# A change to a kernel

A Trainium2 kernel in raw Bass. Each change is traced through the code before it is run; then its result is given, and at the end why.

## The inputs

From the reference program:

~~~python
kernel_name = 'mk_xattn_ffn_d2_seqx_r8_9e6200'
~~~

The reference program's inputs, by name, type and shape:

~~~text
x: float32 [16, 256, 128]
ctx_512: float32 [16, 64, 64]
L0_xattn_Wk: float32 [128, 128]
L0_xattn_bk: float32 [128]
L0_xattn_Wq: float32 [128, 128]
L0_xattn_bq: float32 [128]
L0_xattn_Wv: float32 [128, 128]
L0_xattn_bv: float32 [128]
L0_xattn_Wck: float32 [64, 128]
L0_xattn_bck: float32 [128]
L0_xattn_Wcq: float32 [128, 128]
L0_xattn_bcq: float32 [128]
L0_xattn_Wcv: float32 [64, 128]
L0_xattn_bcv: float32 [128]
L0_xattn_Wp: float32 [128, 128]
L0_xattn_bp: float32 [128]
L0_ffn_w1_w: float32 [512, 128]
L0_ffn_w1_s: float32 [512]
L0_ffn_w2_w: float32 [512, 128]
L0_ffn_w2_s: float32 [512]
L0_ffn_h1_w: float32 [512, 512]
L0_ffn_h1_s: float32 [512]
L0_ffn_h2_w: float32 [512, 512]
L0_ffn_h2_s: float32 [512]
L0_ffn_w3_w: float32 [128, 512]
L0_ffn_w3_s: float32 [128]
L1_xattn_ln1_g: float32 [128]
L1_xattn_ln1_b: float32 [128]
L1_xattn_ln2_g: float32 [128]
L1_xattn_ln2_b: float32 [128]
L1_xattn_a1_wq: float32 [16, 128, 32]
L1_xattn_a1_wk: float32 [16, 128, 32]
L1_xattn_a1_wv: float32 [16, 128, 32]
L1_xattn_a1_li1_w: float32 [512, 128]
L1_xattn_a1_li1_b: float32 [128]
L1_xattn_a1_lnx_g: float32 [128]
L1_xattn_a1_lnx_b: float32 [128]
L1_xattn_a1_lny_g: float32 [128]
L1_xattn_a1_lny_b: float32 [128]
L1_xattn_a1_ln3_g: float32 [128]
L1_xattn_a1_ln3_b: float32 [128]
L1_xattn_a1_li2_w: float32 [128, 512]
L1_xattn_a1_li2_b: float32 [512]
L1_xattn_a1_li3_w: float32 [512, 128]
L1_xattn_a1_li3_b: float32 [128]
L1_xattn_a2_wq: float32 [16, 128, 32]
L1_xattn_a2_wk: float32 [16, 64, 32]
L1_xattn_a2_wv: float32 [16, 64, 32]
L1_xattn_a2_li1_w: float32 [512, 128]
L1_xattn_a2_li1_b: float32 [128]
L1_xattn_a2_lnx_g: float32 [128]
L1_xattn_a2_lnx_b: float32 [128]
L1_xattn_a2_lny_g: float32 [64]
L1_xattn_a2_lny_b: float32 [64]
L1_xattn_a2_ln3_g: float32 [128]
L1_xattn_a2_ln3_b: float32 [128]
L1_xattn_a2_li2_w: float32 [128, 512]
L1_xattn_a2_li2_b: float32 [512]
L1_xattn_a2_li3_w: float32 [512, 128]
L1_xattn_a2_li3_b: float32 [128]
L1_ffn_gate_w: float32 [8, 128]
L1_ffn_gate_b: float32 [8]
L1_ffn_w1: float32 [8, 128, 512]
L1_ffn_b1: float32 [8, 512]
L1_ffn_w2: float32 [8, 512, 128]
L1_ffn_b2: float32 [8, 128]
~~~

## The kernel

This version passes the check below. Parts that the changes do not touch are left out, as marked.

~~~python
from contextlib import ExitStack, contextmanager
import numpy as np
import concourse.bass as bass
from concourse import mybir
from concourse.alu_op_type import AluOpType as ALU
F32 = mybir.dt.float32
F16 = mybir.dt.float16
BF16 = mybir.dt.bfloat16
U32 = mybir.dt.uint32
I32 = mybir.dt.int32
ACT = mybir.ActivationFunctionType
X = mybir.AxisListType.X
P = 128
B, T, C, CC, TC = 16, 256, 128, 64, 64
TILES = B * T // P
# ... lines 16 to 19 left out
EPS = 1e-5
# ... lines 21 to 26 left out
class Prog:
    def __init__(self, nc, ctx, io):
        self.nc, self.ctx, self.io = nc, ctx, io
        self.turn = 0
# ... lines 31 to 38 left out
        before = self.nc.snapshot_sems()
# ... lines 40 to 53 left out
def constants(pr):
    nc = pr.nc
    pr.ident = pr.sb("ident", [P, P])
    pr.ident16 = pr.sb("ident16", [P, P], F16)
    pr.identb = pr.sb("identb", [P, P], BF16)
    pr.hide_later = pr.sb("hide_later", [P, 4, P], BF16)
    pr.quadrant = pr.sb("quadrant", [P, 4])
    pr.pow_half = pr.sb("pow_half", [P, 8])
    pr.pow_one = pr.sb("pow_one", [P, 8])
    pr.ones = pr.sb("ones", [P, P])
# ... lines 64 to 69 left out
    nc.gpsimd.memset(pr.ones[:, :], 1.0).then_inc(s, 1)
    nc.gpsimd.wait_ge(s, 7)
    for m in (pr.ident, pr.ident16, pr.identb):
        nc.gpsimd.affine_select(out=m[:, :], in_=m[:, :], compare_op=ALU.not_equal, fill=1.0, base=0,
                                pattern=[[-1, P]], channel_multiplier=1).then_inc(s, 1)
    nc.gpsimd.affine_select(out=pr.hide_later[:, :, :], in_=pr.hide_later[:, :, :], compare_op=ALU.is_ge,
                            fill=NEG, base=0, pattern=[[0, 4], [-1, P]], channel_multiplier=1).then_inc(s, 1)
    nc.gpsimd.wait_ge(s, 11)
    pr.first = pr.sb("first", [P, 8])
    nc.scalar.wait_ge(s, 7)
    nc.scalar.activation(pr.first[:, :], pr.pow_one[:, :], ACT.Exp)
    sq = pr.ctx.enter_context(nc.semaphore("const_q"))
    nc.vector.memset(pr.quadrant[:, :], 0.0).then_inc(sq, 1)
    nc.vector.wait_ge(sq, 1)
    for j in range(4):
# ... lines 85 to 92 stand in the diff
        self.rstd = pr.sb(name + "_rstd", [P, tiles], F32, mem)
        self.pow_half, self.pow_one = pr.pow_half, pr.pow_one
        self.stats_done, self.aggr_done = pr.sem(name + "_stats"), pr.sem(name + "_aggr")
        self.var_ready, self.rstd_ready = pr.sem(name + "_var"), pr.sem(name + "_rstd")
        self.pow_done = pr.sem(name + "_pow")
    def vector_stats(self, n, src, rows=P):
        v, tiles = self.nc.vector, self.tiles
        mv = self.mv[0:rows]
        for t in range(tiles):
            inst = v.bn_stats(self.stat[0:rows, t, :], src[:, t, :])
        inst.then_inc(self.stats_done, 1)
        v.wait_ge(self.stats_done, n + 1)
# ... lines 105 to 116 stand in the diff
            return
        g.tensor_tensor(tmp[:, 1, :], tmp[:, 0, :], minus, ALU.pow)
        g.tensor_tensor(r, tmp[:, 0, :], half, ALU.pow).then_inc(self.pow_done, 1)
        g.wait_ge(self.pow_done, 4 * n + 1)
        g.tensor_tensor(tmp[:, 2, :], mv[:, :, 1], tmp[:, 1, :], ALU.mult).then_inc(self.pow_done, 1)
        g.wait_ge(self.pow_done, 4 * n + 2)
        g.tensor_scalar(tmp[:, 2, :], tmp[:, 2, :], EPS, None, ALU.add).then_inc(self.pow_done, 1)
        g.wait_ge(self.pow_done, 4 * n + 3)
        g.tensor_tensor(tmp[:, 1, :], tmp[:, 2, :], half, ALU.pow).then_inc(self.pow_done, 1)
        g.wait_ge(self.pow_done, 4 * n + 4)
        g.tensor_tensor(r, r, tmp[:, 1, :], ALU.mult).then_inc(self.rstd_ready, 1)
    def vector_normalise(self, n, out, src, rows=P):
        v = self.nc.vector
        v.wait_ge(self.rstd_ready, n + 1)
        for t in range(self.tiles):
            inst = v.tensor_scalar(out[:, t, :], src[:, t, :], self.mv[0:rows, t, 0:1],
                                   self.rstd[0:rows, t:t + 1], ALU.subtract, ALU.mult)
        return inst
class Weights:
    def __init__(self, pr, mem, tag):
        self.pr, self.mem, self.tag, self.tiles, self.loads = pr, mem, tag, {}, []
        self.sem = pr.sem(tag + "_w")
    def add(self, name, shape, *pairs):
        m = self.tiles[name] = self.pr.sb(f"{self.tag}_w_{name}", shape, F32, self.mem)
        self.loads += [(m[...] if part is None else part(m), source) for part, source in pairs]
    def start(self):
        for to, source in self.loads:
# ... lines 144 to 146 left out
    def __getitem__(self, name):
        return self.tiles[name]
class Ring:
    def __init__(self, size):
        self.size, self.uses, self.place, self.drain = size, [], {}, {}
        self.drained = {"a": 0, "v": 0}
# ... lines 153 to 164 left out
def l0_attention(pr, mem, ffn, meanwhile):
    nc, io, psum = pr.nc, pr.io, pr.psum
    D, G, W = 8, 4, 32
    NM = 3 * D
    SCALE = 1.0 / float(np.sqrt(D))
    U, M, NV = 10, 8, 5
# ... lines 171 to 197 left out
    nm = pr.sb("a_nm", [P, 2, 4, 2, G], F16, mem)
# ... lines 199 to 221 left out
    ln = LayerNorm(pr, "aln", 2, mem)
# ... lines 223 to 227 left out
    den_ready, y_scaled, y_summed, x_done = (pr.sem("a_" + x) for x in ("den_ready", "y_scaled", "y_summed", "x_done"))
    SLOT = {"z": -28, "q0": -20, "q1": -16, "v": -15, "k": -14, "qk0": -24, "kc": -13, "ck": -23, "cv": -13,
            "qk1": -22, "nm": -3, "e0": 12, "e1": 14, "e2": 16, "e3": 18, "e4": 20}
    MAXIMA = {m: m - 12 for m in range(M)}
    FIRST, LAST = -4, B + 1
    def batches(n, u, slots):
        pairs = [(part, *divmod(U * n + u - slot, U)) for part, slot in slots.items()]
        return [(part, batch) for part, batch, rest in pairs if rest == 0 and 0 <= batch < B]
    def projections(n, u):
        return batches(n, u, SLOT)
    DRAIN = {"z": "a", "qk0": "v", "qk1": "v", "ck": "v", "v": "v", "cv": "v", "q0": "a", "q1": "a", "k": "a",
             "kc": "a", "nm": "a", "e0": "v", "e1": "v", "e2": "v", "e3": "a", "e4": "v"}
    ring = Ring(2)
    for n in range(FIRST, LAST + 1):
        for u in range(U):
# ... lines 243 to 255 left out
    def tensor_projection(use):
# ... lines 257 to 278 left out
        elif kind in ("q0", "q1"):
# ... lines 280 to 297 left out
        elif kind == "nm":
            nc.tensor.wait_ge(max_done, M * (n + 1))
            for t in range(2):
                inst = nc.tensor.transpose(bank.bitcast(F16)[0:W, t * P:t * P + P],
                                           nm[:, t, :, :, :].rearrange("p j s g -> p (j s g)"), pr.ident16[:, :])
# ... lines 303 to 331 left out
    def tensor_scores(n, u):
# ... lines 333 to 335 left out
        if n or u:
            nc.tensor.wait_ge(exp_done, U * n + u)
# ... lines 338 to 391 left out
    def tensor_values(n, g):
        if g < G:
            unit = U * n + 2 * g
# ... lines 395 to 407 left out
        else:
            unit = U * n + 8
# ... lines 410 to 418 left out
    def tensor_program():
        for n in range(FIRST, LAST + 1):
            for u in range(U):
                if 0 <= n < B:
# ... lines 423 to 425 left out
                if u in (3, 5, 7, 9) and 0 <= n < B:
                    tensor_values(n, u // 2 - 1)
                if u == 1 and 0 <= n - 1 < B:
# ... lines 429 to 440 left out
    def vector_max(n, m):
# ... lines 442 to 444 left out
        if m == 0 and n:
            nc.vector.wait_ge(pro_full, ring.full(("nm", n - 1)))
        if kind == "late":
            out, groups = nm[:, 1, pe, 0, 2 * pair:2 * pair + 2], 2
        elif kind == "early":
            out, groups = nm[:, 0, pe, 0, :], 4
        else:
            for t in range(2):
                inst = nc.vector.tensor_reduce(
                    nm[:, t, pe, 1, :], psum[:, 2:4, t * T:t * T + T].rearrange("p i (a b) -> p i a b", a=G), X,
# ... lines 455 to 488 left out
    def vector_epilogue(n, k, bank):
# ... lines 490 to 505 left out
        else:
# ... lines 507 to 510 left out
            nc.vector.tensor_tensor(dst, dst, res[:, :, :], ALU.add).then_inc(x_done, 1)
    def vector_program():
        for n in range(FIRST, LAST + 1):
            for u in range(U):
# ... lines 515 to 521 left out
                if n == B - 1 and u in (2, 5):
                    ffn.vector_normed(0, u // 5)
                if n == B and u in (2, 5):
                    ffn.vector_normed(1, u // 5)
    def scalar_projection(use):
# ... lines 527 to 532 left out
        elif kind in ("q0", "q1"):
# ... lines 534 to 541 left out
        elif kind == "nm":
# ... lines 543 to 553 left out
    def freed(unit):
        n, u = divmod(unit - 5, U)
        return NV * n + min(u // 2, 4) + 1
    def scalar_scores(n, u):
        unit = U * n + u
# ... lines 559 to 569 left out
    def scalar_program():
        for n in range(FIRST, LAST + 1):
            for u in range(U):
                if 0 <= n < B:
# ... lines 574 to 604 left out
    def gpsimd_select(n, u):
        unit = U * n + u
# ... lines 607 to 610 left out
    def gpsimd_program():
        for n in range(FIRST, LAST + 1):
            for u in range(U):
                if u < 8 and 0 <= n < B:
                    gpsimd_select(n, u)
                for _, batch in batches(n, u, {0: -33}):
                    ln.gpsimd_rstd(batch)
                for _, batch in batches(n, u, {0: -24}):
# ... lines 619 to 623 left out
                if n >= B - 1 and u == 3 and n <= B:
                    ffn.ln.gpsimd_rstd(n - B + 1)
    def sync_program():
        for n in range(B):
            nc.sync.wait_ge(pro_a, ring.drain[("nm", n)][1])
# ... lines 629 to 637 left out
class FirstFfn:
    def __init__(self, pr, mem):
        self.nc, self.io, self.x = pr.nc, pr.io, pr.x
        w = self.w = Weights(pr, mem, "f")
        for name in ("w1_s", "w2_s", "h1_s", "h2_s"):
            w.add(name, [P, K4], (None, pr.io["L0_ffn_" + name]))
        w.add("w3_s", [P, C], (None, pr.io["L0_ffn_w3_s"].partition_broadcast(P)))
        self.start = w.start
        self.shapes = {"w1_w": [P, HID], "w2_w": [P, HID], "h1_w": [P, K4, HID], "h2_w": [P, K4, HID], "w3_w": [P, K4, C]}
        self.parts = {x: [pr.sb(f"f_{x}{half}", shape, F16, mem) for half in "hl"] for x, shape in self.shapes.items()}
        self.z = [pr.sb(f"f_z{i}", [P, 4, C], F32, mem) for i in range(2)]
        self.ln = LayerNorm(pr, "f_ln", 4, mem)
        self.high, self.low, self.z_ready, self.pro_full = (
            pr.sem("f_" + x) for x in ("high", "low", "z", "pro_full"))
        self.pieces = [("w1_w", None), ("w2_w", None), *(("h1_w", k) for k in range(K4)),
                       *(("h2_w", k) for k in range(K4)), ("w3_w", None)]
    def stage(self, mem):
        self.w.mem = mem
# ... lines 656 to 667 left out
    def vector_normed(self, n, k):
        tokens = self.x[:, 4 * n:4 * n + 4, :]
        if k == 0:
            self.ln.vector_stats(n, tokens)
        else:
            if n >= 2:
                self.nc.vector.wait_ge(self.pro_full, n - 1)
            self.ln.vector_normalise(n, self.z[n % 2], tokens).then_inc(self.z_ready, 1)
def l0_ffn(pr, mem, early, after, meanwhile):
    nc, psum = pr.nc, pr.psum
    w, parts, z, ln, z_ready, pro_full = early.w, early.parts, early.z, early.ln, early.z_ready, early.pro_full
# ... lines 679 to 682 left out
    spare = [pr.xo[:, 4 * i:4 * i + 4, :].rearrange("p t c -> p (t c)") for i in range(7)]
    gate, whole, zT, res = spare[0:2], spare[2:4], [], pr.xo[:, 24:28, :]
# ... lines 685 to 689 left out
    after.later_memory(mem, early.free_tiles(), [m[:, :, :].bitcast(F32) for two in hT for m in two])
# ... lines 691 to 699 left out
    after.tokens_done, after.sums_free, after.done = added, y_out, LAST
    def next_slot(n, slot):
        s = SLOTS * (n - NB) + slot - 1
        return s if after.FIRST <= s <= LAST else None
# ... lines 704 to 753 left out
        to = slice(t * P, t * P + P)
# ... lines 755 to 762 left out
    def tensor_program():
        for n in range(-1, NB + 1):
            for slot in range(SLOTS):
# ... lines 766 to 773 left out
                if next_slot(n, slot) is not None:
                    after.tensor_slot(next_slot(n, slot))
# ... lines 776 to 792 left out
    def vector_closing(n):
        tokens = pr.x[:, 4 * n:4 * n + 4, :]
# ... lines 795 to 800 left out
        nc.vector.tensor_tensor(tokens, tokens, res[:, :, :], ALU.add).then_inc(added, 1)
    def vector_program():
        for n in range(-1, NB + 1):
            for slot in range(SLOTS):
# ... lines 805 to 822 left out
                if next_slot(n, slot) is not None:
                    after.vector_slot(next_slot(n, slot))
# ... lines 825 to 841 left out
    def scalar_program():
        for n in range(-1, NB + 1):
            for slot in range(SLOTS):
# ... lines 845 to 851 left out
                if next_slot(n, slot) is not None:
                    after.scalar_slot(next_slot(n, slot))
    def gpsimd_program():
        for i in range(3):
            after.gpsimd_split(i)
        for n in range(2, NB):
            ln.gpsimd_rstd(n)
        for s in range(after.FIRST, LAST + 1):
            after.gpsimd_slot(s)
    pr.fence()
    meanwhile()
    after.vector_prepare()
# ... lines 864 to 867 left out
def mha_weights(pr, mem, tag, pre, norm):
# ... lines 869 to 871 left out
    for name, rows in (("wq", C), ("wk", ck), ("wv", ck)):
        w.add(name, [rows, HID], (None, q(f"{pre}_{name}")))
    w.add("li1", [P, K4, C], (None, q(pre + "_li1_w")))
    for name, source, rows in (("gx", "lnx_g", C), ("bx", "lnx_b", C), ("gy", "lny_g", ck), ("by", "lny_b", ck)):
        w.add(name, [rows, 1], (None, q(f"{pre}_{source}").unsqueeze(1)))
# ... lines 877 to 879 left out
def mha_ffn_weights(pr, mem, tag, pre):
    w = Weights(pr, mem, tag)
    q = lambda x: pr.io[f"L1_xattn_{pre}_{x}"]
# ... lines 883 to 888 left out
def mha_ffn(pr, mem, tag, w, dst, meanwhile, after=None, routing=None):
    nc, psum, src = pr.nc, pr.psum, pr.xo
# ... lines 891 to 896 left out
    ln = LayerNorm(pr, tag + "_ln", 4, mem)
    z_ready, pro_full, zT_ready = (pr.sem(f"{tag}_{x}") for x in ("z", "pro_full", "zT"))
    full, act_done, y_full, y_out, added = (pr.sem(f"{tag}_{x}") for x in ("full", "act", "y_full", "y_out", "added"))
# ... lines 900 to 905 left out
    if after:
        after.tokens_done, after.banks_free, after.banks_free_at, after.done = added, act_done, 4 * NB, -2
    def next_slot(n, slot):
        s = SLOTS * (n - NB) + slot - 5
        return s if after and after.FIRST <= s <= after.done else None
    def tensor_program():
        for n in range(-1, LAST + 1):
            for slot in range(SLOTS):
# ... lines 914 to 921 left out
                if next_slot(n, slot) is not None:
                    after.tensor_slot(next_slot(n, slot))
# ... lines 924 to 940 left out
        bank, to = psum[:, 4, :], slice(t * P, t * P + P)
# ... lines 942 to 950 left out
    def vector_closing(n):
        tokens = dst[:, 4 * n:4 * n + 4, :]
# ... lines 953 to 958 left out
        if routing:
            routing.vector_tokens(n, tokens, res[:, :, :])
        else:
            nc.vector.tensor_tensor(tokens, tokens, res[:, :, :], ALU.add).then_inc(added, 1)
    def vector_normed(n, k):
        tokens = src[:, 4 * n:4 * n + 4, :]
        if k == 0:
            ln.vector_stats(n, tokens)
        else:
            if n >= 2:
                nc.vector.wait_ge(pro_full, n - 1)
            ln.vector_normalise(n, z[n % 2], tokens).then_inc(z_ready, 1)
    def vector_next(n, slots):
        for slot in slots:
            if next_slot(n, slot) is not None:
# ... lines 974 to 979 stand in the diff
                routing.vector_first(n - 3)
            if 0 <= n + 2 < NB:
                vector_normed(n + 2, 0)
            if routed(n - 2):
                routing.vector_normed(n - 2, 1)
            if routed(n - 3):
                routing.vector_second(n - 3)
            vector_next(n, (0,))
            if n == NB:
                vector_closing(n - 1)
            vector_next(n, (1,))
            if 0 <= n + 2 < NB:
                vector_normed(n + 2, 1)
            vector_next(n, (2,))
            if n == 0 and routing:
                routing.vector_prepare()
# ... lines 996 to 1004 left out
    def scalar_program():
        for n in range(-1, LAST + 1):
            for slot in range(SLOTS):
# ... lines 1008 to 1015 left out
                if next_slot(n, slot) is not None:
                    after.scalar_slot(next_slot(n, slot))
                if slot == 3 and routed(n - 2):
                    routing.scalar_turn(n - 2)
    def gpsimd_program():
        for n in range(-2, LAST + 1):
# ... lines 1022 to 1024 left out
                ln.gpsimd_rstd(n + 2)
            if n == 0 and routing:
                routing.gpsimd_prepare()
            if n == 0 and after:
                for i in range(3):
                    after.gpsimd_split(i)
            for slot in range(SLOTS):
                if next_slot(n, slot) is not None:
                    after.gpsimd_slot(next_slot(n, slot))
            if routed(n - 3):
                routing.gpsimd_send(n - 3)
    def sync_program():
        for n in range(NB):
            routing.sync_store(n)
        for p in range(3):
# ... lines 1040 to 1047 stand in the diff
    gpsimd_program()
    if routing:
        sync_program()
class SelfAttention:
    U, G, D = 8, 4, 32
    SLOT = {"nm": -1, "z": -17, "q0": -16, "k0": -15, "q1": -14, "k1": -13, "v0": -12, "v1": -11, "o": 22}
    FIRST_MAX, FIRST, LAST = -9, -34, 8 * (B - 1) + 24
    SCALE = float(D) ** -0.5
    def __init__(self, pr, mem, tag, w):
        self.pr, self.nc, self.w, self.tag = pr, pr.nc, w, tag
        G, H2 = self.G, range(3)
        sb = lambda name, shape, dt=F32: pr.sb(f"{tag}_{name}", shape, dt, mem)
        self.z = [sb(f"z{i}", [P, 2, C]) for i in range(2)]
        self.zi = sb("zi", [P, 2, C])
        self.zT = [sb("zTx", [P, T]), sb("zTy", [P, T])]
        self.zTh = [sb("zTxh", [P, T], F16), sb("zTyh", [P, T], F16)]
        self.zTl = [sb("zTxl", [P, T], F16), sb("zTyl", [P, T], F16)]
        self.halves = {x: [sb(f"{x}{half}", [P, HID], F16) for half in "hl"] for x in ("wq", "wk", "wv")}
        self.QT = [[sb(f"QT{half}{i}", [P, G, T], F16) for half in "hl"] for i in H2]
        self.KT = [[sb(f"KT{half}{i}", [P, G, T], F16) for half in "hl"] for i in H2]
        self.V = [sb(f"V{i}", [P, 2, HID]) for i in H2]
        self.nm = sb("nm", [P, 2, P], F16)
        self.group_row = sb("group_row", [P, G, P], F16)
        self.group_col = sb("group_col", [P, G, self.D])
        self.group = sb("group", [P, G])
        self.ln_in = LayerNorm(pr, tag + "_lni", 2, mem, twice=True)
        self.ln_x = LayerNorm(pr, tag + "_lnx", 2, mem)
        sem = lambda name: pr.sem(f"{tag}_{name}")
        self.split_high, self.split_low = sem("split_high"), sem("split_low")
        self.u_done, self.u_ready, self.z_ready, self.z_low = sem("u_done"), sem("u_ready"), sem("z"), sem("z_low")
        self.pro_full, self.pro_a, self.pro_v, self.high = sem("pro_full"), sem("pro_a"), sem("pro_v"), sem("high")
        self.max_full, self.max_done = sem("max_full"), sem("max")
        self.st_full, self.exp_done, self.sel_done = sem("st_full"), sem("exp"), sem("sel")
        self.sums_done, self.av_done, self.num_out = sem("sums"), sem("av"), sem("num")
        self.rden_done, self.rb_there, self.oT_ready = sem("rden"), sem("rb"), sem("oT")
        self.xo_done, self.x_done = sem("xo_done"), sem("x_done")
        self.prepared = sem("prepared")
        self.ring, self.highs = Ring(2), {}
        for s in range(self.FIRST, self.LAST + 1):
            for use in self.parts(s, self.SLOT):
                self.ring.add(use, "v" if use[0][0] in "qk" else "a")
                if use[0][0] in "qk":
                    self.highs[use] = len(self.highs) + 1
    def later_memory(self, mem, tiles, probs):
        *self.num, self.rb, self.oT = tiles
        self.prob = [m.rearrange("p (i a) t -> p i (a t)", i=2) for m in probs]
        sb = lambda name, shape, dt=F32: self.pr.sb(f"{self.tag}_{name}", shape, dt, mem)
# ... lines 1095 to 1098 left out
    def parts(self, s, slots):
        pairs = [(part, *divmod(s - slot, self.U)) for part, slot in slots.items()]
        return [(part, batch) for part, batch, rest in pairs if rest == 0 and 0 <= batch < B]
    def bank_of(self, use):
        return self.pr.psum[:, (5, 7)[self.ring.slot(use)], :]
    def tokens(self, m, n):
        return m[:, 2 * n:2 * n + 2, :]
    def row2(self, name):
        return self.w[name][:, :].unsqueeze(1).to_broadcast([P, 2, C])
    def vector_prepare(self):
        v, G, done = self.nc.vector, self.G, self.prepared
        v.memset(self.nm[:, :, :], 0.0)
        v.memset(self.group_col[:, :, :], 0.0).then_inc(done, 1)
        v.tensor_reduce(self.group[:, :], self.pr.ident[:, :].rearrange("p (j r) -> p r j", r=32)[:, 0:G, :], X,
                        ALU.add).then_inc(done, 1)
        v.wait_ge(done, 2)
        for g in range(G):
            v.memset(self.group_col[:, g, :].rearrange("p (k r) -> p k r", r=G)[:, :, g], 1.0)
        v.tensor_copy(self.group_row[:, :, :], self.group[:, :].unsqueeze(2).to_broadcast([P, G, P])).then_inc(done, 1)
# ... lines 1118 to 1131 left out
    def tensor_projection(self, use):
# ... lines 1133 to 1141 left out
        elif kind in "qk":
            (wh, wl), y = self.halves["w" + kind], kind == "k"
            if part == "q0":
# ... lines 1145 to 1147 left out
            for i in range(2):
# ... lines 1149 to 1152 left out
                if part == "q0" and i == 0:
# ... lines 1154 to 1161 left out
        elif part == "nm":
            t.wait_ge(self.max_done, self.U * (n + 1))
            for i in range(2):
                inst = t.transpose(bank.bitcast(F16)[:, i * P:i * P + P], self.nm[:, i, :], self.pr.ident16[:, :])
# ... lines 1166 to 1173 left out
    def tensor_block(self, s):
        t, psum, U, D = self.nc.tensor, self.pr.psum, self.U, self.D
        n, u = divmod(s, U)
        nx, m = divmod(s - self.FIRST_MAX, U)
        scores, maxima = 0 <= n < B, 0 <= nx < B
        heads = lambda unit: [(unit // 2, slice(D * (2 * (unit % 2) + i), D * (2 * (unit % 2) + i) + D)) for i in range(2)]
        if scores:
            if u == 0:
                self.tensor_drained(("nm", n))
            if s:
                t.wait_ge(self.exp_done, s)
        if maxima:
            self.tensor_drained((f"k{m // 4}", nx))
            if nx or m:
                t.wait_ge(self.max_done, U * nx + m)
# ... lines 1189 to 1209 left out
    def tensor_sums(self, n, g):
        t, unit, D = self.nc.tensor, self.U * n + 2 * g, self.D
# ... lines 1212 to 1214 left out
        elif g == 0:
            t.wait_ge(self.sums_free, B // 2)
# ... lines 1217 to 1222 left out
    def tensor_values(self, n, g):
        t, unit, D = self.nc.tensor, self.U * n + 2 * g, self.D
# ... lines 1225 to 1239 left out
    def tensor_slot(self, s):
# ... lines 1241 to 1245 left out
        for use in self.parts(s, self.SLOT):
            self.tensor_projection(use)
    def vector_normed(self, n, k):
        v, un = self.nc.vector, self.tokens(self.pr.u, n)
        if k == 0:
            if self.FIRST + self.U * n <= self.done:
                v.wait_ge(self.tokens_done, n // 2 + 1)
            self.ln_in.vector_stats(n, self.tokens(self.pr.x, n))
        elif k == 1:
            if n:
                v.wait_ge(self.u_ready, n)
            self.ln_in.vector_normalise(n, self.zi, self.tokens(self.pr.x, n)).then_inc(self.u_done, 1)
        elif k == 2:
            v.wait_ge(self.u_ready, n + 1)
            self.ln_x.vector_stats(n, un)
        else:
            if n >= 2:
                v.wait_ge(self.pro_full, self.ring.full(("z", n - 2)))
            self.ln_x.vector_normalise(n, self.z[n % 2], un).then_inc(self.z_ready, 1)
    def vector_max(self, n, m):
        v, (g, e) = self.nc.vector, divmod(m, 2)
        v.wait_ge(self.max_full, self.U * n + m + 1)
        if m == 0 and n:
            v.wait_ge(self.pro_full, self.ring.full(("nm", n - 1)))
        v.tensor_reduce(self.nm[:, :, :].rearrange("p t (j r) -> p j t r", r=32)[:, 2 * e:2 * e + 2, :, g],
# ... lines 1271 to 1278 left out
    def vector_output(self, n):
        v, out = self.nc.vector, self.tokens(self.pr.xo, n)
        v.wait_ge(self.pro_a, self.ring.drain[("o", n)][1])
        v.tensor_tensor(out, self.res[:, :, :], self.row2("li1_b"), ALU.add).then_inc(self.xo_done, 1)
        v.wait_ge(self.xo_done, 2 * n + 1)
        v.tensor_tensor(out, out, self.tokens(self.pr.u, n), ALU.add).then_inc(self.xo_done, 1)
# ... lines 1285 to 1297 left out
    def vector_slot(self, s):
        nx, m = divmod(s - self.FIRST_MAX, self.U)
        for _, n in self.parts(s, {0: 9}):
            self.vector_rden(n)
        if 0 <= nx < B:
            self.vector_max(nx, m)
        for use in self.parts(s - 1, self.SLOT):
            if use[0][0] in "qk":
                self.vector_low(use)
        for _, n in self.parts(s, {0: 24}):
            self.vector_output(n)
        for _, n in self.parts(s, {0: 15}):
# ... lines 1310 to 1312 left out
    def scalar_projection(self, use):
# ... lines 1314 to 1328 left out
        elif part == "nm":
# ... lines 1330 to 1348 left out
    def scalar_slot(self, s):
        if 0 <= s < self.U * B:
# ... lines 1351 to 1353 left out
        for use in self.parts(s, self.SLOT):
# ... lines 1355 to 1365 left out
    def gpsimd_unnormed(self, n):
# ... lines 1367 to 1370 left out
        g.tensor_tensor(self.tokens(self.pr.u, n), zi, self.row2("b"), ALU.add).then_inc(self.u_ready, 1)
# ... lines 1372 to 1379 left out
    def gpsimd_output(self, n):
        g, un = self.nc.gpsimd, self.tokens(self.pr.u, n)
        g.wait_ge(self.xo_done, 2 * n + 2)
        g.tensor_tensor(un, un, self.tokens(self.pr.xo, n), ALU.add).then_inc(self.x_done, 1)
    def gpsimd_slot(self, s):
        for _, n in self.parts(s, {0: -17}):
            self.gpsimd_low(n)
        if 0 <= s < self.U * B:
            self.gpsimd_select(s)
        for _, n in self.parts(s, {0: -33}):
            self.ln_in.gpsimd_rstd(n)
        for _, n in self.parts(s, {0: -26}):
            self.gpsimd_unnormed(n)
        for _, n in self.parts(s, {0: -21}):
            self.ln_x.gpsimd_rstd(n)
        for _, n in self.parts(s, {0: 24}):
            self.gpsimd_output(n)
    def sync_program(self):
        y = self.nc.sync
        for n in range(B):
            y.wait_ge(self.rden_done, n + 1)
            if n:
                y.wait_ge(self.oT_ready, n)
            for g in range(self.G):
                y.dma_start(self.rb[:, g, :], self.rden[g:P:4, :].unsqueeze(1).to_broadcast([P // 4, 4, T])).then_inc(
                    self.rb_there, 16)
    def run(self):
        for s in range(self.done + 1, self.LAST + 1):
            self.tensor_slot(s)
        for s in range(self.done + 1, self.LAST + 1):
            self.vector_slot(s)
        for s in range(self.done + 1, self.LAST + 1):
            self.scalar_slot(s)
        for s in range(self.done + 1, self.LAST + 1):
            self.gpsimd_slot(s)
        self.sync_program()
# ... lines 1416 to 1422 stand in the diff
    def __init__(self, pr, mem, tag, w, tiles):
        self.pr, self.nc, self.w, self.tag = pr, pr.nc, w, tag
        G, H2 = self.G, range(2)
        sb = lambda name, shape, dt=F32: pr.sb(f"{tag}_{name}", shape, dt, mem)
        self.z = [sb(f"z{i}", [P, 2, C]) for i in H2]
        self.zc = [sb(f"zc{i}", [P, 1, CC]) for i in H2]
        self.zi = sb("zi", [P, 2, C])
        self.zT, self.cT = ([sb(f"{x}T{k}", [rows, cols], F32 if k == "w" else F16) for k in "whl"]
                            for x, rows, cols in (("z", P, T), ("c", CC, P)))
        self.halves = {x: [sb(f"{x}{half}", [rows, HID], F16) for half in "hl"]
                       for x, rows in (("wq", P), ("wk", CC), ("wv", CC))}
        self.QT = [[sb(f"QT{half}{i}", [P, G, T], F16) for half in "hl"] for i in H2]
        self.KT = [[sb(f"KT{half}{i}", [P, G, TC], F16) for half in "hl"] for i in H2]
        self.V = [sb(f"V{i}", [P, H // 2, 2, self.D]) for i in H2]
        self.nm = sb("nm", [P, 2, P], F16)
        self.nmT = [sb(f"nmT{i}", [P, T], F16) for i in H2]
        self.prob = [sb(f"prob{i}", [P, 2, 2 * T]) for i in range(3)]
        self.rden = sb("rden", [P, T])
        *self.num, self.rb, self.oT = tiles
        self.res, self.more = sb("res", [P, 2, C]), sb("more", [P, 2, C])
# ... lines 1443 to 1450 stand in the diff
        self.pro_full, self.pro_a, self.pro_v, self.high = sem("pro_full"), sem("pro_a"), sem("pro_v"), sem("high")
        self.max_full, self.max_done = sem("max_full"), sem("max")
        self.st_full, self.exp_done, self.av_done, self.num_out = sem("st_full"), sem("exp"), sem("av"), sem("num")
        self.rden_done, self.rb_there, self.oT_ready = sem("rden"), sem("rb"), sem("oT")
        self.xo_done, self.more_done, self.x_done = sem("xo_done"), sem("more_done"), sem("x_done")
        self.ring, self.highs = Ring(2), {}
        for s in range(self.FIRST, self.LAST + 1):
            for use in self.parts(s, self.SLOT):
                self.ring.add(use, "v" if use[0][0] in "qk" else "a")
                if use[0][0] in "qk":
                    self.highs[use] = len(self.highs) + 1
    def parts(self, s, slots):
        pairs = [(part, *divmod(s - slot, self.U)) for part, slot in slots.items()]
        return [(part, batch) for part, batch, rest in pairs if rest == 0 and 0 <= batch < B]
    def bank_of(self, use):
        return self.pr.psum[:, (5, 7)[self.ring.slot(use)], :]
    def tokens(self, m, n):
        return m[:, 2 * n:2 * n + 2, :]
    def row2(self, name):
        return self.w[name][:, :].unsqueeze(1).to_broadcast([P, 2, C])
    def vector_prepare(self):
        v, G, done = self.nc.vector, self.G, self.prepared
        v.memset(self.nm[:, :, :], 0.0)
        for m in self.V:
            v.memset(m[...], 0.0)
        v.memset(self.group_col[...], 0.0).then_inc(done, 1)
        v.tensor_reduce(self.group[:, :], self.pr.ident[:, :].rearrange("p (j r) -> p r j", r=32)[:, 0:G, :], X,
                        ALU.add).then_inc(done, 1)
        v.wait_ge(done, 2)
        for g in range(G):
            for a in range(2):
                half = self.group_col[TC * a:TC * a + TC, g, a, :].rearrange("p (k r) -> p k r", r=G)
                v.memset(half[:, :, g], 1.0)
        v.tensor_copy(self.group_row[:, :, :], self.group[:, :].unsqueeze(2).to_broadcast([P, G, TC])).then_inc(done, 1)
# ... lines 1485 to 1498 left out
    def tensor_projection(self, use):
# ... lines 1500 to 1535 left out
        elif part == "nm":
            t.wait_ge(self.max_done, 2 * (n + 1))
            for i in range(2):
                inst = t.transpose(bank.bitcast(F16)[:, i * P:i * P + P], self.nm[:, i, :], self.pr.ident16[:, :])
# ... lines 1540 to 1564 left out
    def tensor_scores(self, n, e):
# ... lines 1566 to 1568 left out
        to = lambda i, j: self.pr.psum[TC * (j % 2):TC * (j % 2) + TC, 2 * e + j // 2, i * T:i * T + T]
# ... lines 1570 to 1575 left out
        if e == 0:
            self.tensor_drained(("nm", n))
# ... lines 1578 to 1604 left out
    def tensor_slot(self, s):
        for e, n in self.parts(s, self.SCORES):
            self.tensor_scores(n, e)
        for _, n in self.parts(s, {0: self.MAXIMA}):
# ... lines 1609 to 1611 left out
        for use in self.parts(s, self.SLOT):
            self.tensor_projection(use)
    def vector_normed(self, n, k):
        v, un, ctx = self.nc.vector, self.tokens(self.pr.u, n), self.pr.ctx2[:, n:n + 1, :]
        if k == 0:
            if self.FIRST + self.U * n <= self.done:
                v.wait_ge(self.tokens_done, n // 2 + 1)
            self.ln_in.vector_stats(n, un)
        elif k == 1:
            if n:
                v.wait_ge(self.u_ready, n)
            self.ln_in.vector_normalise(n, self.zi, un).then_inc(self.u_done, 1)
        elif k == 2:
            if n == 0:
                v.wait_ge(self.pr.ctx2_in, 32)
            self.ln_c.vector_stats(n, ctx)
        elif k == 3:
            v.wait_ge(self.u_ready, n + 1)
            self.ln_x.vector_stats(n, un)
        else:
            if n >= 2:
                v.wait_ge(self.pro_full, self.ring.full(("z", n - 2)))
            self.ln_c.vector_normalise(n, self.zc[n % 2], ctx).then_inc(self.z_ready, 1)
            self.ln_x.vector_normalise(n, self.z[n % 2], un).then_inc(self.z_ready, 1)
    def vector_max(self, n):
        v = self.nc.vector
        v.wait_ge(self.max_full, n + 1)
        if n:
            v.wait_ge(self.pro_full, self.ring.full(("nm", n - 1)))
        for i in range(2):
            v.tensor_reduce(self.nm[:, i, :].rearrange("p (j r) -> p j r", r=32)[:, :, 0:self.G],
                            self.pr.psum[:, 0:4, i * T:i * T + T].rearrange("p j (g k) -> p j g k", g=self.G), X, ALU.max,
                            negate=True).then_inc(self.max_done, 1)
    def vector_low(self, use):
        part, n = use
        if part == "k":
            (high, low), bank = (m[:, :, :].rearrange("p g t -> p (g t)") for m in self.KT[n % 2]), self.bank_of(use)[:, 0:T]
        else:
            k = int(part[1])
# ... lines 1651 to 1658 stand in the diff
        v.tensor_tensor(out, out, self.tokens(self.pr.u, n), ALU.add).then_inc(self.xo_done, 1)
    def vector_rden(self, n):
        v = self.nc.vector
        v.wait_ge(self.av_done, 2 * (n + 1))
        if n:
            v.wait_ge(self.rb_there, 64 * n)
        v.reciprocal(self.rden[:, :], self.pr.psum[:, 6, 0:T]).then_inc(self.rden_done, 1)
    def vector_scaled(self, n):
        v = self.nc.vector
        v.wait_ge(self.rb_there, 64 * (n + 1))
        v.wait_ge(self.num_out, 2 * (n + 1))
        if n:
            v.wait_ge(self.pro_full, self.ring.full(("o", n - 1)))
        v.tensor_tensor(self.oT[:, :, :], self.num[n % 2][:, :, :], self.rb[:, :, :], ALU.mult).then_inc(self.oT_ready, 1)
    def vector_slot(self, s):
        for _, n in self.parts(s, {0: self.MAXIMA}):
            self.vector_max(n)
        for use in self.parts(s, self.SLOT):
            if use[0][0] in "qk":
                self.vector_low(use)
        for _, n in self.parts(s, {0: 6}):
# ... lines 1680 to 1688 stand in the diff
        a.wait_ge(self.pro_full, self.ring.full(use))
        if part == "z":
            if n:
                a.wait_ge(self.z_low, n)
                a.wait_ge(self.pro_full, self.ring.full(("v", n - 1)))
            for tiles, taken, gain, offset in ((self.cT, bank[0:CC, T:T + P], "gy", "by"), (self.zT, bank[:, 0:T], "gx", "bx")):
                for to in tiles[0:2]:
                    inst = a.activation(to[:, :], taken, ACT.Identity, bias=self.w[offset][:, :], scale=self.w[gain][:, :])
            inst.then_inc(self.pro_a, 1)
        elif part == "k":
            a.activation(self.KT[n % 2][0][:, :, :].rearrange("p g t -> p (g t)"), bank[:, 0:T], ACT.Copy).then_inc(self.high, 1)
        elif part[0] == "q":
            k = int(part[1])
            a.activation(self.QT[n % 2][0][:, 2 * k:2 * k + 2, :].rearrange("p g t -> p (g t)"), bank,
                         ACT.Copy).then_inc(self.high, 1)
# ... lines 1704 to 1709 left out
        elif part == "nm":
# ... lines 1711 to 1729 left out
    def scalar_slot(self, s):
        for e, n in self.parts(s, self.SCORES):
            self.scalar_scores(n, e)
        for use in self.parts(s, self.SLOT):
            self.scalar_projection(use)
        for e, n in self.parts(s, {0: 3, 1: 5}):
            self.scalar_values(n, e)
    def gpsimd_unnormed(self, n):
        g, zi = self.nc.gpsimd, self.zi[:, :, :]
        g.wait_ge(self.u_done, 2 * n + 1)
        g.tensor_tensor(zi, zi, self.row2("g"), ALU.mult).then_inc(self.u_done, 1)
        g.wait_ge(self.u_done, 2 * n + 2)
        g.tensor_tensor(self.tokens(self.pr.u, n), zi, self.row2("b"), ALU.add).then_inc(self.u_ready, 1)
    def gpsimd_low(self, n):
        g = self.nc.gpsimd
        g.wait_ge(self.pro_a, self.ring.drain[("z", n)][1])
        if n:
            g.wait_ge(self.pro_full, self.ring.full(("v", n - 1)))
        for whole, high, low in (self.cT, self.zT):
            inst = g.tensor_tensor(low[:, :], whole[:, :], high[:, :], ALU.subtract)
# ... lines 1750 to 1755 stand in the diff
        g.tensor_tensor(self.more[:, :, :], self.tokens(self.pr.u, n), self.tokens(self.pr.xo, n), ALU.add).then_inc(self.more_done, 1)
        g.wait_ge(self.more_done, n + 1)
        g.tensor_tensor(x, x, self.more[:, :, :], ALU.add).then_inc(self.x_done, 1)
    def gpsimd_slot(self, s):
        for _, n in self.parts(s, {0: -11}):
            self.gpsimd_low(n)
        for _, n in self.parts(s, {0: -22}):
            self.ln_in.gpsimd_rstd(n)
        for _, n in self.parts(s, {0: -20}):
            self.gpsimd_unnormed(n)
        for _, n in self.parts(s, {0: -17}):
            self.ln_c.gpsimd_rstd(n)
        for _, n in self.parts(s, {0: -15}):
            self.ln_x.gpsimd_rstd(n)
        for _, n in self.parts(s, {0: 16}):
            self.gpsimd_output(n)
    def sync_program(self):
        y = self.nc.sync
        for n in range(B):
# ... lines 1775 to 1793 left out
    pr.tokens_in = nc.dram_tensor("expert_in", [E * CAP + TILES * P, ROW], F32).ap()
    pr.empty = pr.sb("empty", [P, CT, ROW])
    spare = pr.sb("spare", [P, CT], I32)
    pr.spare, pr.empty_made, pr.cleared = spare, pr.sem("empty_made"), pr.sem("cleared")
def by_tile(rows, first, tiles=CT):
    return rows[first:first + tiles * P, :].rearrange("(t p) c -> p t c", p=P)
# ... lines 1800 to 1808 left out
class Routing:
    def __init__(self, pr, mem, dst):
        self.pr, self.nc, self.dst = pr, pr.nc, dst.rearrange("b (t p) c -> p (b t) c", p=P)
        self.out_rows = dst.rearrange("b t c -> (b t) c")
        io, sb, sem = pr.io, lambda name, shape, dt=F32: pr.sb("m_" + name, shape, dt, mem), lambda x: pr.sem("m_" + x)
        self.w1 = [sb(f"w1_{i}", [P, HID]) for i in range(2)]
        self.w2 = [sb(f"w2_{i}", [P, K4, C]) for i in range(2)]
        self.b1 = [sb(f"b1_{i}", [P, K4]) for i in range(2)]
        self.b2 = [sb(f"b2_{i}", [P, C]) for i in range(2)]
        self.gate_w, self.gate_b = sb("gate_w", [P, E]), sb("gate_b", [1, E])
        self.iota_i, self.iota_e = sb("iota_i", [P, 4, E], I32), sb("iota_e", [P, 4, E])
        self.token_i, self.token, self.own = sb("token_i", [P, TILES], I32), sb("token", [P, TILES]), sb("own", [P, TILES])
        self.earlier = sb("earlier", [P, P])
        self.send = [sb(f"send{i}", [P, 4, ROW]) for i in range(3)]
        self.zT = sb("zT", [P, N4])
        self.pick, self.hot, self.count = (sb(x, [P, 4, E]) for x in ("pick", "hot", "count"))
        self.top, self.idx, self.place, self.row = (sb(x, [P, 4]) for x in ("top", "idx", "place", "row"))
        self.carry, self.sum = [sb(f"carry{i}", [P, E]) for i in range(2)], sb("sum", [P, E])
        self.row_u = [sb(f"row_u{i}", [P, 4], U32) for i in range(3)]
        self.ln = LayerNorm(pr, "m_ln", 4, mem)
        self.gates, self.first_in, self.second_in = sem("gates"), sem("first_in"), sem("second_in")
        self.made, self.counted = sem("made"), sem("counted")
        self.added, self.z_ready, self.zT_full, self.zT_out, self.scored = (
            sem(x) for x in ("added", "z", "zT_full", "zT_out", "scored"))
        self.logits_read, self.route, self.place_full, self.masked, self.row_ready = (
            sem(x) for x in ("logits_read", "route", "place_full", "masked", "row_ready"))
        self.there = [sem(f"there{i}") for i in range(3)]
        self.x_stored = [sem(f"x_stored{i}") for i in range(3)]
    def part(self, n, first, size):
        return self.send[n % 3][:, :, first:first + size]
    def tokens(self, n):
        return self.part(n, C, C)
# ... lines 1841 to 1874 left out
    def vector_prepare(self):
        v, counted = self.nc.vector, self.counted
        v.memset(self.carry[0][:, :], 0.0)
        v.wait_ge(self.made, 2)
        v.tensor_copy(self.iota_e[:, :, :], self.iota_i[:, :, :])
        v.tensor_copy(self.token[:, :], self.token_i[:, :]).then_inc(counted, 1)
        v.wait_ge(counted, 1)
        v.tensor_scalar(self.own[:, :], self.token[:, :], float(E * CAP), None, ALU.add).then_inc(counted, 1)
        v.wait_ge(counted, 2)
# ... lines 1884 to 1892 left out
    def sync_store(self, n):
        y, p = self.nc.sync, n % 3
        y.wait_ge(self.added, n + 1)
        y.dma_start(self.dst[:, 4 * n:4 * n + 4, :], self.tokens(n)).then_inc(self.x_stored[p], 16)
    def vector_tokens(self, n, tokens, res):
# ... lines 1898 to 1901 left out
        v.tensor_tensor(self.tokens(n), tokens, res, ALU.add).then_inc(self.added, 1)
    def vector_normed(self, n, k):
        v = self.nc.vector
        if k == 0:
            v.wait_ge(self.added, n + 1)
            self.ln.vector_stats(n, self.tokens(n))
        else:
            self.ln.vector_normalise(n, self.part(n, 0, C), self.tokens(n)).then_inc(self.z_ready, 1)
# ... lines 1910 to 1979 left out
def experts(pr, mem, r):
# ... lines 1981 to 1985 left out
    hT = [m[:, 0:K4 * CT, :].rearrange("p (k t) c -> p k (t c)", k=K4) for m in (pr.u, pr.xo)]
# ... lines 1987 to 2132 left out
def program(nc, io, out, per):
    with ExitStack() as ctx:
        pr = Prog(nc, ctx, io)
        pr.psum = ctx.enter_context(nc.psum_tensor("psum", [P, 8, 512], F32))
        pr.x = pr.sb("x_sb", [P, TILES, C])
        pr.ctxT = pr.sb("ctxT", [CC, B, TC])
        pr.ctx2 = pr.sb("ctx2", [P, B, CC])
        pr.x_in = [pr.sem(f"x_in{i}") for i in range(8)]
        pr.ctxT_in, pr.ctx2_in = pr.sem("ctxT_in"), pr.sem("ctx2_in")
# ... lines 2142 to 2154 left out
        with pr.phase() as b_outer:
# ... lines 2156 to 2161 left out
            pr.xo = pr.sb("xo_sb", [P, TILES, C], F32, b_outer)
# ... lines 2163 to 2167 left out
            with ExitStack() as c_outer:
                c = mha_weights(pr, c_outer, "c", "a2", "ln2")
                cf = mha_ffn_weights(pr, c_outer, "cf", "a2")
                with pr.phase() as mem:
                    c_stage = CrossAttention(pr, mem, "c", c, f.free_tiles())
                    mha_ffn(pr, mem, "bf", bf, pr.u, lambda: (c.start(), cf.start()), after=c_stage)
# ... lines 2174 to 2206 left out
def kernel(**inputs):
# ... lines 2208 to 2211 left out
    for _ in range(2):
        nc = bacc.Bacc("TRN2", target_bir_lowering=False, num_devices=1)
        io = {k: nc.dram_tensor(f"in_{k}_dram", v.shape, mybir.dt.from_np(v.dtype), kind="ExternalInput").ap()
              for k, v in arrays.items()}
        out = nc.dram_tensor("out_0_dram", (B, T, C), F32, kind="ExternalOutput").ap()
# ... lines 2217 to 2219 left out
~~~

## The check

Each version is built for the chip and then run in the instruction-level simulator with its race detector on. The run must end, and the outputs must be finite and agree with the reference within bounds. A version can fail by a data race, a semaphore race, a deadlock, NaN or inf, wrong values, a read of memory that it has not written, or a refusal by the build. The simulator fills memory that was never written with NaN and refuses most reads of bytes that still belong to an earlier tile. The race detector takes semaphore waits and drains, with what follows from them, as order. Queue order serves between TensorE's matmuls and transposes, except in the row-tile case below; on another engine it does not order a compute instruction's write after an earlier compute instruction's read, whatever the distance. It also counts as data races, when nothing orders them, two engines on one PSUM bank and 32-partition quadrant, reads included; two matmuls from different row tiles of one tiling mode into one bank and quadrant; and two Pool instructions in which different Q7 cores both read or both write the same 16 partitions, the cores being counted from each operand's start partition. A wait on an engine's compute instruction covers its earlier compute instructions. Most reads of SBUF or PSUM bytes last written under another tensor's name are refused, padding included.

## Change 1, to the kernel above

~~~diff
--- before.py
+++ after.py
@@ -85,8 +85,8 @@
         nc.vector.memset(pr.quadrant[32 * j:32 * j + 32, j:j + 1], 1.0).then_inc(sq, 1)
     nc.vector.wait_ge(sq, 5)
 class LayerNorm:
-    def __init__(self, pr, name, tiles, mem, twice=False):
-        self.nc, self.tiles, self.twice = pr.nc, tiles, twice
+    def __init__(self, pr, name, tiles, mem, twice=False, add=False):
+        self.nc, self.tiles, self.twice, self.add = pr.nc, tiles, twice, add
         self.stat = pr.sb(name + "_stat", [P, tiles, 6], F32, mem)
         self.mv = pr.sb(name + "_mv", [P, tiles, 2], F32, mem)
         self.tmp = pr.sb(name + "_tmp", [P, 3, tiles], F32, mem)
@@ -105,12 +105,17 @@
         for t in range(tiles):
             inst = v.bn_aggr(mv[:, t, :], self.stat[0:rows, t, :])
         inst.then_inc(self.aggr_done, 1)
+        if self.add:
+            return
         v.wait_ge(self.aggr_done, n + 1)
         v.tensor_scalar(self.tmp[0:rows, 0, :], mv[:, :, 1], EPS, None, ALU.add).then_inc(self.var_ready, 1)
     def gpsimd_rstd(self, n, rows=P):
         g = self.nc.gpsimd
         mv, tmp, r = self.mv[0:rows], self.tmp[0:rows], self.rstd[0:rows, :]
         half, minus = self.pow_half[0:rows, 0:self.tiles], self.pow_one[0:rows, 0:self.tiles]
+        if self.add:
+            g.wait_ge(self.aggr_done, n + 1)
+            g.tensor_scalar(tmp[:, 0, :], mv[:, :, 1], EPS, None, ALU.add).then_inc(self.var_ready, 1)
         g.wait_ge(self.var_ready, n + 1)
         if not self.twice:
             g.tensor_tensor(r, tmp[:, 0, :], half, ALU.pow).then_inc(self.rstd_ready, 1)
@@ -974,6 +979,8 @@
                 after.vector_slot(next_slot(n, slot))
     def vector_program():
         for n in range(-2, LAST + 1):
+            if n == 0 and after:
+                after.vector_prepare()
             if routed(n - 2):
                 routing.vector_normed(n - 2, 0)
             if routed(n - 3):
@@ -1040,8 +1047,6 @@
             nc.sync.wait_ge(routing.there[p], 64 * len(range(p, NB, 3)))
     pr.fence()
     meanwhile()
-    if after:
-        after.vector_prepare()
     tensor_program()
     vector_program()
     scalar_program()
@@ -1416,7 +1421,7 @@
         self.pr.fence()
 class CrossAttention:
     U, G, D = 8, 4, 32
-    SLOT = {"z": -11, "k": -8, "q0": -7, "q1": -5, "v": -4, "nm": -1, "o": 14}
+    SLOT = {"z": -11, "k": -8, "q0": -7, "q1": -6, "v": -4, "nm": -1, "o": 14}
     SCORES, VALUES, MAXIMA = {0: 0, 1: 2}, {0: 3, 1: 5}, -4
     FIRST, LAST = -23, 8 * (B - 1) + 17
     SCALE = float(D) ** -0.5
@@ -1443,8 +1448,8 @@
         self.group_row = sb("group_row", [P, G, TC], F16)
         self.group_col = sb("group_col", [P, G, 2, self.D])
         self.group = sb("group", [P, G])
-        self.ln_in, self.ln_x = LayerNorm(pr, tag + "_lni", 2, mem), LayerNorm(pr, tag + "_lnx", 2, mem)
-        self.ln_c = LayerNorm(pr, tag + "_lnc", 1, mem)
+        self.ln_in, self.ln_x, self.ln_c = (LayerNorm(pr, f"{tag}_ln{x}", tiles, mem, add=True)
+                                            for x, tiles in (("i", 2), ("x", 2), ("c", 1)))
         sem = lambda name: pr.sem(f"{tag}_{name}")
         self.split_high, self.split_low, self.prepared = sem("split_high"), sem("split_low"), sem("prepared")
         self.u_done, self.u_ready, self.z_ready, self.z_low = sem("u_done"), sem("u_ready"), sem("z"), sem("z_low")
@@ -1651,8 +1656,8 @@
             (high, low), bank = (m[:, 2 * k:2 * k + 2, :].rearrange("p g t -> p (g t)") for m in self.QT[n % 2]), self.bank_of(use)
         self.nc.vector.wait_ge(self.high, self.highs[use])
         self.nc.vector.tensor_tensor(low, bank, high, ALU.subtract).then_inc(self.pro_v, 1)
-    def vector_output(self, n):
-        v, out = self.nc.vector, self.tokens(self.pr.xo, n)
+    def output(self, v, n):
+        out = self.tokens(self.pr.xo, n)
         v.wait_ge(self.pro_a, self.ring.drain[("o", n)][1])
         v.tensor_tensor(out, self.res[:, :, :], self.row2("li1_b"), ALU.add).then_inc(self.xo_done, 1)
         v.wait_ge(self.xo_done, 2 * n + 1)
@@ -1680,9 +1685,9 @@
             self.vector_rden(n)
         for _, n in self.parts(s, {0: 11}):
             self.vector_scaled(n)
-        for _, n in self.parts(s, {0: 15}):
-            self.vector_output(n)
-        for k, n in self.parts(s, {0: -23, 1: -21, 2: -18, 3: -16, 4: -13}):
+        if s == self.U * (B - 1) + 15:
+            self.output(self.nc.vector, B - 1)
+        for k, n in self.parts(s, {4: -13, 0: -23, 1: -21, 2: -18, 3: -16}):
             self.vector_normed(n, k)
     def scalar_projection(self, use):
         a, (part, n), bank = self.nc.scalar, use, self.bank_of(use)
@@ -1750,6 +1755,8 @@
         inst.then_inc(self.z_low, 1)
     def gpsimd_output(self, n):
         g, x = self.nc.gpsimd, self.tokens(self.pr.x, n)
+        if n < B - 1:
+            self.output(g, n)
         g.wait_ge(self.xo_done, 2 * n + 2)
         if n:
             g.wait_ge(self.x_done, n)
~~~

### Trace

1. Hunks in order.
 - `LayerNorm.__init__` gains `add`.
 - `vector_stats` returns after `bn_aggr` when `add` is set. `gpsimd_rstd` then does the EPS add on Pool, touching `tmp`, `mv`, `aggr_done` and `var_ready`.
 - `after.vector_prepare()` moves from after the fence to Vector's `n == 0` trip in `mha_ffn`.
 - `SLOT["q1"]` goes from -5 to -6 (banks 5 and 7, `high`, `pro_v`).
 - The three cross-attention norms take `add=True`.
 - `vector_output` becomes `output(v, n)`.
 - `vector_slot` runs it only for batch 15, at s = 135, and lists `normed` with k = 4 first.
 - `gpsimd_output` runs it on Pool for n < 15 (`xo`, `res`, `u`, `xo_done`).

2. EPS add on Pool, first trip n = 0. `inst.then_inc(self.aggr_done, 1)` gives 1, and Pool's `g.wait_ge(self.aggr_done, n + 1)` meets it. The add writes `tmp[:, 0, :]` and raises `var_ready` to 1, and `g.wait_ge(self.var_ready, n + 1)` stands before the pow. The read of `tmp` therefore follows its write. `g.tensor_scalar` with an immediate on SBUF is already a Pool form in the `twice` branch, and every operand starts at partition 0. Legal and ordered.

3. Does dropping Vector's wait on `aggr_done` leave a hazard on `stat`, `mv` or `tmp`? For `ln_in`, stats(n) runs at 8n-23, normalise(n) at 8n-21 and stats(n+1) at 8n-15. Normalise waits `rstd_ready >= n + 1`, which follows Pool's pow, the add and `aggr_done`. So bn_aggr(n) and Pool's reads are over before bn_stats(n+1) writes `stat`. The read of `mv` in normalise(n) is covered by `v.wait_ge(self.stats_done, n + 1)` one batch later, before bn_aggr rewrites `mv`. Pool's next write of `tmp` sits behind the next `aggr_done`, itself behind `rstd_ready`. For `ln_c` (stats -18, normalise -13, next stats -10) and `ln_x` (-16, -13, -8) the same order holds. The last trip, n = 15, has no successor.

4. `vector_prepare` at n = 0: can a consumer precede it? Its printed waits are on `prepared`, raised by Vector itself, so it cannot block on another engine there. `vector_normed` and `vector_max` of the cross stage come through `next_slot`, with s from -23 on, in trips after n = 0 and up to n = NB = 8; the value of SLOTS is left out. Scalar's first write of `V` comes after a projection that depends on `z_ready`, raised by a later Vector instruction, and a wait on it covers the memset. The loop `range(-2, LAST + 1)` reaches 0 once. Readers of `group_row` and `group_col` are in left-out lines, but `prepared` still reaches its values.

5. q1 at -6. Residues mod 8 are k 0, q0 1, q1 2 (was 3), v 4, z 5, o 6, nm 7. Nothing else used residue 3, so the order in which `ring.add` sees the uses is unchanged. Bank slots, `highs` and drain counts are unchanged too. Tensor issues q1(n+1) at 8n+2, after `tensor_scores(n, 1)`. It fills `QT[(n+1)%2]`, last read by scores(n-1) at 8n-6, earlier on Tensor's queue. Scalar and Vector drain q1 in the same slot, before maxima(n+1) at 8n+4. No circular wait appears.

6. Order of k. Only s = 3 mod 8 holds two entries: k = 4 for batch n and k = 1 for n+1. k = 4 needs `ln_x` rstd(n), which Pool issues at 8n-15, two slots earlier. The two touch different tiles (`z`, `zc` against `zi`). The swap is harmless.

7. Output on Pool, middle trip n = 5, slot 56. Pool waits `pro_a` for o(5), issued at slot 54. It adds `res` and `row2("li1_b")` into `xo`, all SBUF, and raises `xo_done` to 11. It waits 11, adds `u`, raises it to 12 and waits 12. Every read of `xo` follows its write. The u tokens were written by Pool long before, with `u_ready` waited on by Vector ahead of the chain to o(5). Scalar's refill of `res` for o(6) at slot 62 must wait for the first of these adds; that line lies in 1711 to 1729, left out. Pool's slots hold no work that o(5) depends on after slot 56, so there is no deadlock.

8. Last trips: who raises `xo_done`? Batch 14 is on Pool at slot 128, raising it to 29 and then 30. Batch 15 is on Vector at s = 135, raising it to 31 and then 32. Question: is Vector's first increment ordered after Pool's second? Vector's `output` has only `v.wait_ge(self.pro_a, self.ring.drain[("o", n)][1])` in front of its add. That wait follows Scalar's drain of o(15) into the single `res`. Protecting `res` needs only `xo_done >= 29`, since the second add reads `out` and `u`, not `res`.

9. Is there another path from Pool's increment to 30? Vector's late work is `vector_rden(15)` at 126, waiting `av_done` and `rb_there`, then `vector_scaled(15)` at 131, waiting `rb_there`, `num_out` and `pro_full`. Those come from Tensor, sync and Scalar. Vector's last wait on a Pool result is normalise(15) at slot 107, and Pool's output(14) is issued later, at 128. `x_done` and `more_done` are not waited on by Vector in any printed line. No printed wait orders the two.

10. Consequence. With `xo_done` at 29, Vector's first add for batch 15 may bring it to 30 while Pool's `out + u` for batch 14 is in flight. Pool's `g.wait_ge(self.xo_done, 2 * n + 2)` with n = 14 asks for 30 and can be met by the wrong increment. Likewise `v.wait_ge(self.xo_done, 31)` can be met by Pool's second increment plus Vector's first in either order. Before the change all these increments came from one engine, each behind a wait on the previous, so the ambiguity is new. The Trainium skill's big-picture page says the engines run in parallel and synchronise only through semaphores, so slot numbers 128 and 135 give no order. The one escape likely to be there is a left-out Scalar wait asking for 30 rather than 29.

11. Weighing. The norm rewrite, the q1 shift and the moved prepare all close. The fault found is the shared count `xo_done` at the hand-over from Pool (batch 14) to Vector (batch 15), where the printed lines give no order between Pool's increment to 30 and Vector's. A race detector would be expected to report it as a semaphore race even if timing keeps the values right. A read of unfinished `xo` data would be its follow-on. The forecast is a semaphore race, with doubt left by the unseen Scalar wait.

Verdict before the run: it fails with a semaphore race (chance of passing: 37 in 100).

### Result

The version failed with a semaphore race.

~~~text
SemaphoreRace: DVE (I-24234) increments semaphore 163:c_xo_done from 30 to 31 and is not ordered after Pool (I-25136)'s wait for it >= 30, which can be met by Pool (I-25134) (incremented it to 30) and also by this update: on hardware the wait may pass after either.
~~~

## Trying a fix

Steps 8 to 10 found it. DVE (I-24234) is Vector's first add of batch 15, raising c_xo_done from 30 to 31. Pool (I-25134) is batch 14's second add, raising it to 30, and Pool (I-25136) is on the wait for 30. Vector needs its own wait for 30.

~~~diff
--- before.py
+++ after.py
@@ -1687,4 +1687,5 @@
             self.vector_scaled(n)
         if s == self.U * (B - 1) + 15:
+            self.nc.vector.wait_ge(self.xo_done, 2 * (B - 1))
             self.output(self.nc.vector, B - 1)
         for k, n in self.parts(s, {4: -13, 0: -23, 1: -21, 2: -18, 3: -16}):
~~~

Vector's wait for 30 orders both its increments after the ones that Pool's waits for 29 and 30 count, which is enough for a wait for at least a count. Pool raises 30 at slot 128 from o(14), which needs nothing of Vector's slot 135, so no circular wait appears. Counts and space stay the same. What remains is a second fault in left-out lines, such as Scalar's guard of res; the printed orders suggest none. Chance of passing: 88 in 100.

The patched version passed the check.

The run confirms that the patch cures the fault, though the patched version was not run on a chip. The wait for 30 adds only the missing order, and the change stays whole. What it gives up is the overlap of Vector's first add of batch 15 with Pool's second add of batch 14. The printed lines show no other hand-over of `xo_done` between engines. The other hunks passed together, none tested alone.

## Why change 1 failed

An increment that a wait for at least a count did not count is safe when it is ordered after that wait, or after the increments that the wait counted. The message's rule names the first of these, and the passing run fits the second.

In the kernel before the change one engine made every increment of `xo_done` and Pool only waited, so no second engine's update could take the place of a counted one.

Chip harm is not settled (not run): Scalar's wait before refilling `res` is left out, and Pool's early read would be of its own preceding output.

The trace in hindsight. Steps 8 and 9 decided it. The result bears out their finding that nothing orders Vector's first increment of batch 15 at the hand-over.

In step 10, "`v.wait_ge(self.xo_done, 31)` can be met by Pool's second increment plus Vector's first in either order" is true as a count, but the "Likewise" before it wrongly makes it a second ambiguity: from 29, reaching 31 takes both, so no increment can stand in for another. Its "each behind a wait on the previous" is false of the printed code: only the second add of a batch waits on `xo_done`, and the first add's own wait is on `pro_a`.

Its "one escape" holds as reasoning: a Scalar wait for 30 ahead of the drain of o(15) would put Vector's update after Pool's increments, and the patched version passed on that same order, supplied by Vector's own wait. The result shows that the left-out lines do not give it. Steps 4, 7 and 8 rested partly on left-out lines: readers of `group_row`, Scalar's writes of `V`, and the refill of `res`.

To carry over. When the increments of one semaphore come to be divided between engines, take each wait for at least a count. Check that every increment which it does not count is ordered after that wait, or after the increments that it counts. Here the place to look was the hand-over from Pool to Vector.
